# Filler matmuls on TensorE during the idle stretches of `project` and the opening of `attend`

A Trainium2 kernel in raw Bass, reviewed for correctness before it was run.

## The reference

~~~python
import numpy as np
import jax
import jax.numpy as jnp
def _softmax(x, axis=-1):
    return jax.nn.softmax(x, axis=axis)
def _gelu(x):
    return jax.nn.gelu(x, approximate=True)
def _silu(x):
    return jax.nn.silu(x)
def _sigmoid(x):
    return jax.nn.sigmoid(x)
def _layernorm(x, axis=-1, eps=1e-05):
    m = jnp.mean(x, axis=axis, keepdims=True)
    v = jnp.var(x, axis=axis, keepdims=True)
    return (x - m) / jnp.sqrt(v + eps)
def _scatter_add(tgt, idx, src, axis=0):
    return tgt.at[idx].add(src)
def _segment_sum(src, seg, n):
    return jax.ops.segment_sum(src, seg, n)
kernel_name = 'mk_macaron_d1_jaxref_r4_7463c1'
def setup_inputs(seed: int=0):
    np.random.seed(seed)
    _w = jnp.asarray
    def _L0_attn_setup():
        import jax, jax.numpy as jnp
        import numpy as np
        EMBED_DIM = 256
        NUM_HEADS = 16
        HEAD_DIM = EMBED_DIM // NUM_HEADS
        LAMBDA_ENTANGLE = 0.35
        key = jax.random.key(seed)
        ks = jax.random.split(key, 10)
        B, S, D = (2, 512, EMBED_DIM)
        init = 1.0 / np.sqrt(D)
        x = jax.random.normal(ks[0], (B, S, D), dtype=jnp.float32)
        Wq = jax.random.uniform(ks[1], (D, D), jnp.float32, -init, init)
        bq = jax.random.uniform(ks[2], (D,), jnp.float32, -init, init)
        Wk = jax.random.uniform(ks[3], (D, D), jnp.float32, -init, init)
        bk = jax.random.uniform(ks[4], (D,), jnp.float32, -init, init)
        Wv = jax.random.uniform(ks[5], (D, D), jnp.float32, -init, init)
        bv = jax.random.uniform(ks[6], (D,), jnp.float32, -init, init)
        Wo = jax.random.uniform(ks[7], (D, D), jnp.float32, -init, init)
        bo = jax.random.uniform(ks[8], (D,), jnp.float32, -init, init)
        J_attn = jax.random.normal(ks[9], (NUM_HEADS, HEAD_DIM, HEAD_DIM), dtype=jnp.float32) * 0.02
        lambda_attn = jnp.asarray(LAMBDA_ENTANGLE, dtype=jnp.float32)
        return {'x': x, 'Wq': Wq, 'bq': bq, 'Wk': Wk, 'bk': bk, 'Wv': Wv, 'bv': bv, 'Wo': Wo, 'bo': bo, 'J_attn': J_attn, 'lambda_attn': lambda_attn}
    _L0_attn_in = _L0_attn_setup()
    def _L0_ffn_setup():
        import math
        import jax, jax.numpy as jnp
        import numpy as np
        B, T, H = (4, 512, 256)
        E, K, F = (8, 2, 512)
        CAP_FACTOR = 1.25
        def _moe_forward(x, Wg, W_in, W_out):
            b, t, h = x.shape
            xf = x.reshape(-1, h)
            S = xf.shape[0]
            C = int(math.ceil(K * S / E * CAP_FACTOR))
            logits = xf @ Wg
            probs = jax.nn.softmax(logits, axis=-1)
            top_vals, top_idx = jax.lax.top_k(probs, K)
            flat_idx = top_idx.T.reshape(-1)
            onehot = jax.nn.one_hot(flat_idx, E, dtype=jnp.int32)
            cum = jnp.cumsum(onehot, axis=0) - 1
            loc = jnp.take_along_axis(cum, flat_idx[:, None], axis=1)[:, 0]
            loc = loc.reshape(K, S).T
            keep = loc < C
            gates = top_vals * keep.astype(top_vals.dtype)
            denom = jnp.maximum(gates.sum(-1, keepdims=True), 1e-09)
            gates = gates / denom
            loc_c = jnp.where(keep, loc, C)
            e_flat = top_idx.reshape(-1)
            l_flat = loc_c.reshape(-1)
            xk = jnp.broadcast_to(xf[:, None, :], (S, K, h)).reshape(-1, h)
            xk = jnp.where(keep.reshape(-1, 1), xk, 0.0)
            buf = jnp.zeros((E, C + 1, h), x.dtype).at[e_flat, l_flat].set(xk)
            inp = buf[:, :C]
            hid = jnp.einsum('ech,ehf->ecf', inp, W_in)
            a, g = jnp.split(hid, 2, axis=-1)
            hid = jax.nn.gelu(a, approximate=False) * g
            out_e = jnp.einsum('ecf,efh->ech', hid, W_out)
            out_pad = jnp.concatenate([out_e, jnp.zeros((E, 1, h), out_e.dtype)], axis=1)
            gathered = out_pad[e_flat, l_flat].reshape(S, K, h)
            y = (gathered * gates[..., None]).sum(axis=1)
            return y.reshape(b, t, h)
        key = jax.random.key(seed)
        k1, k2, k3, k4 = jax.random.split(key, 4)
        x = jax.random.normal(k1, (B, T, H), dtype=jnp.float32)
        Wg = jax.random.normal(k2, (H, E), dtype=jnp.float32) * 0.02
        W_in = jax.random.normal(k3, (E, H, 2 * F), dtype=jnp.float32) * (1.0 / math.sqrt(H))
        W_out = jax.random.normal(k4, (E, F, H), dtype=jnp.float32) * (1.0 / math.sqrt(F))
        return {'x': x, 'Wg': Wg, 'W_in': W_in, 'W_out': W_out}
    _L0_ffn_in = _L0_ffn_setup()
    _d = {'L0_attn_x': _L0_attn_in['x'], 'L0_attn_Wq': _L0_attn_in['Wq'], 'L0_attn_bq': _L0_attn_in['bq'], 'L0_attn_Wk': _L0_attn_in['Wk'], 'L0_attn_bk': _L0_attn_in['bk'], 'L0_attn_Wv': _L0_attn_in['Wv'], 'L0_attn_bv': _L0_attn_in['bv'], 'L0_attn_Wo': _L0_attn_in['Wo'], 'L0_attn_bo': _L0_attn_in['bo'], 'L0_attn_J_attn': _L0_attn_in['J_attn'], 'L0_attn_lambda_attn': _L0_attn_in['lambda_attn'], 'L0_ffn_Wg': _L0_ffn_in['Wg'], 'L0_ffn_W_in': _L0_ffn_in['W_in'], 'L0_ffn_W_out': _L0_ffn_in['W_out']}
    _x0 = _d['L0_attn_x']
    _d['L0_attn_x'] = jax.random.normal(jax.random.fold_in(jax.random.key(seed), 1), (4, 1024, 256), dtype=_x0.dtype)
    del _x0
    return _d
def reference(L0_attn_x, L0_attn_Wq, L0_attn_bq, L0_attn_Wk, L0_attn_bk, L0_attn_Wv, L0_attn_bv, L0_attn_Wo, L0_attn_bo, L0_attn_J_attn, L0_attn_lambda_attn, L0_ffn_Wg, L0_ffn_W_in, L0_ffn_W_out):
    def _L0_attn_ref(x, Wq, bq, Wk, bk, Wv, bv, Wo, bo, J_attn, lambda_attn):
        import jax, jax.numpy as jnp
        import numpy as np
        EMBED_DIM = 256
        NUM_HEADS = 16
        HEAD_DIM = EMBED_DIM // NUM_HEADS
        LAMBDA_ENTANGLE = 0.35
        B, S, D = x.shape
        H, Hd = (NUM_HEADS, HEAD_DIM)
        scale = jnp.sqrt(jnp.asarray(Hd, dtype=x.dtype))
        def heads(W, b):
            y = jnp.einsum('bsd,ed->bse', x, W) + b
            return y.reshape(B, S, H, Hd).transpose(0, 2, 1, 3)
        Q = heads(Wq, bq)
        K = heads(Wk, bk)
        V = heads(Wv, bv)
        scores = jnp.einsum('bhid,bhjd->bhij', Q, K) / scale
        QJ = jnp.einsum('bhid,hde->bhie', jnp.tanh(Q), J_attn)
        delta = jnp.einsum('bhie,bhje->bhij', QJ, jnp.tanh(K))
        scores = scores + lambda_attn * delta
        causal = jnp.triu(jnp.ones((S, S), dtype=bool), k=1)
        scores = jnp.where(causal, -jnp.inf, scores)
        probs = jax.nn.softmax(scores, axis=-1)
        out = jnp.einsum('bhij,bhjd->bhid', probs, V)
        out = out.transpose(0, 2, 1, 3).reshape(B, S, D)
        return jnp.einsum('bsd,ed->bse', out, Wo) + bo
    def _L0_ffn_ref(x, Wg, W_in, W_out):
        import math
        import jax, jax.numpy as jnp
        import numpy as np
        B, T, H = (4, 512, 256)
        E, K, F = (8, 2, 512)
        CAP_FACTOR = 1.25
        def _moe_forward(x, Wg, W_in, W_out):
            b, t, h = x.shape
            xf = x.reshape(-1, h)
            S = xf.shape[0]
            C = int(math.ceil(K * S / E * CAP_FACTOR))
            logits = xf @ Wg
            probs = jax.nn.softmax(logits, axis=-1)
            top_vals, top_idx = jax.lax.top_k(probs, K)
            flat_idx = top_idx.T.reshape(-1)
            onehot = jax.nn.one_hot(flat_idx, E, dtype=jnp.int32)
            cum = jnp.cumsum(onehot, axis=0) - 1
            loc = jnp.take_along_axis(cum, flat_idx[:, None], axis=1)[:, 0]
            loc = loc.reshape(K, S).T
            keep = loc < C
            gates = top_vals * keep.astype(top_vals.dtype)
            denom = jnp.maximum(gates.sum(-1, keepdims=True), 1e-09)
            gates = gates / denom
            loc_c = jnp.where(keep, loc, C)
            e_flat = top_idx.reshape(-1)
            l_flat = loc_c.reshape(-1)
            xk = jnp.broadcast_to(xf[:, None, :], (S, K, h)).reshape(-1, h)
            xk = jnp.where(keep.reshape(-1, 1), xk, 0.0)
            buf = jnp.zeros((E, C + 1, h), x.dtype).at[e_flat, l_flat].set(xk)
            inp = buf[:, :C]
            hid = jnp.einsum('ech,ehf->ecf', inp, W_in)
            a, g = jnp.split(hid, 2, axis=-1)
            hid = jax.nn.gelu(a, approximate=False) * g
            out_e = jnp.einsum('ecf,efh->ech', hid, W_out)
            out_pad = jnp.concatenate([out_e, jnp.zeros((E, 1, h), out_e.dtype)], axis=1)
            gathered = out_pad[e_flat, l_flat].reshape(S, K, h)
            y = (gathered * gates[..., None]).sum(axis=1)
            return y.reshape(b, t, h)
        return _moe_forward(x, Wg, W_in, W_out)
    x = L0_attn_x
    x = x + 0.5 * _L0_ffn_ref(_layernorm(x, axis=-1), L0_ffn_Wg, L0_ffn_W_in, L0_ffn_W_out)
    x = x + _L0_attn_ref(_layernorm(x, axis=-1), L0_attn_Wq, L0_attn_bq, L0_attn_Wk, L0_attn_bk, L0_attn_Wv, L0_attn_bv, L0_attn_Wo, L0_attn_bo, L0_attn_J_attn, L0_attn_lambda_attn)
    x = x + 0.5 * _L0_ffn_ref(_layernorm(x, axis=-1), L0_ffn_Wg, L0_ffn_W_in, L0_ffn_W_out)
    return x
_drawn_inputs = setup_inputs
def setup_inputs(seed=0):
    import zlib
    import numpy as np
    out = dict(_drawn_inputs(seed))
    spreads = {}
    factors = {'L0_attn_Wq': 2.742, 'L0_attn_bq': 31.771, 'L0_attn_bk': 64.0, 'L0_attn_J_attn': 23.214}
    for name, (base, spread) in spreads.items():
        noise = np.random.default_rng([zlib.crc32(name.encode()), seed]).standard_normal(out[name].shape)
        drawn = base * np.exp(spread * noise) if base else spread * noise
        out[name] = jnp.asarray(drawn.astype(out[name].dtype))
    for name, factor in factors.items():
        out[name] = (out[name] * factor).astype(out[name].dtype)
    return out
~~~

## The kernel before

This version passed the check below.

Parts that the change does not touch are left out, as marked.

~~~python
from contextlib import ExitStack
import concourse.bass as bass
from concourse import mybir
F32 = mybir.dt.float32
F32R = mybir.dt.float32r
BF16 = mybir.dt.bfloat16
I32 = mybir.dt.int32
ALU = mybir.AluOpType
ACT = mybir.ActivationFunctionType
AX = mybir.AxisListType
P = 128
BATCH, SEQ, D = 4, 1024, 256
TOK = BATCH * SEQ
NT = TOK // P
KD = D // P
EXP, TOPK, FF = 8, 2, 512
CAP = 1280
ST = CAP // P
KF = FF // P
NK = TOPK * NT
SLOTS = EXP * ST
ROW = 264
LN_EPS = 1e-5
CHUNKS = [(0, 512), (512, 512), (1024, 256)]
FIRST_CHUNKS = [(0, 256), (256, 512), (768, 512)]
SLOTS_IN = [0, 1, 2]
FIRST_SLOTS_IN = [2, 0, 1]
NUMBER0 = 64
APART = 32
class Kit:
# ... lines 31 to 40 left out
    def sb(self, name, shape, dt=F32, ctx=None):
        return (ctx or self.ctx).enter_context(self.nc.sbuf_tensor(name, shape, dt))
    def ps(self, name, shape, ctx=None, dt=F32):
        return (ctx or self.ctx).enter_context(self.nc.psum_tensor(f"{name}_psum", shape, dt))
# ... lines 45 to 48 left out
    def sems_until(self, ctx, prefix, names):
        some = [ctx.enter_context(self.nc.semaphore(f"{prefix}_{n}")) for n in names.split()]
# ... lines 51 to 56 left out
    def sem(self, name):
        return self.ctx.enter_context(self.nc.semaphore(name))
# ... lines 59 to 94 left out
MASKED = -1e38
HEADS, HD = 16, 16
GH = 4
NG = HEADS // GH
HP = 32
HV = HD + 1
PACK = 6 * HD
KT = SEQ // P
QC = 512
# ... lines 104 to 151 left out
NIN, NOUT = KD * 2 * FF, KF * D
FIRST_PARTS = 2
W_PARTS = [(z * NIN // 2, (z + 1) * NIN // 2) for z in range(2)] + [(NIN, NIN + NOUT)]
# ... lines 155 to 175 left out
EARLY_TILES = 6
# ... lines 177 to 183 left out
HEADS_K = P // HD
PER_LANE = HEADS_K * SEQ // P
# ... lines 186 to 202 left out
TAIL = NT - SEQ // P
IN_ATTENTION = TAIL - SEQ // P
def route(kit, c, r, x_dram, wg_dram, w_in_dram, w_out_dram, xn_dram, sum_dram, held, tail=None):
    nc, x, wg = kit.nc, c["x"], c["wg"]
    CH, G = 2, NT // 4
    U = NT // CH
    PIECES = 4
    N = NK // PIECES
    PARTS = [slice(0, U), slice(U, NT)] if r == 0 else [slice(0, U), slice(U, U + U // 2), slice(U + U // 2, NT)]
    H = G // 2
    with ExitStack() as ctx:
        sb = lambda n, s, dt=F32: kit.sb(f"r{r}_{n}", s, dt, ctx)
        ps = lambda n, s: kit.ps(f"r{r}_{n}", s, ctx)
        LATE = SLOTS - ST
# ... lines 217 to 247 left out
        if tail:
# ... lines 249 to 252 left out
            NY, PAIRS = len(y_at), SEQ // P // 2
            PER_HALF = PAIRS // 2
# ... lines 255 to 265 left out
        BY_ACT = (1, 2, 3) if r == 0 else (0, 1, 2, 3, 4, 5)
        BY_DVE = [g for g in range(G) if g not in BY_ACT]
# ... lines 268 to 484 left out
        def scalar(act):
# ... lines 486 to 491 left out
            def turned(g):
                act.wait_ge(tposed, g + 1)
                if g >= 2:
                    act.wait_ge(lgT_done, g // 2)
                nc.scalar.copy(xnT[g % 2][:], tp[g][:]).then_inc(xnT_ready, 1)
            def taken(h):
                act.wait_ge(lgT_done, h + 1)
# ... lines 499 to 566 left out
        def tensor(pe):
# ... lines 568 to 604 left out
            if tail:
# ... lines 606 to 609 left out
                for z in range(2):
                    nc.tensor.matmul(spread_ps[:, z, :], spreader[:], by_head[:, z * QC:(z + 1) * QC], start=True, stop=True).then_inc(spread, 1)
                for v in range(2, PAIRS + 1):
                    pair(v)
# ... lines 614 to 653 left out
            nc.tensor.matmul(rank_ps, c["ones_bf"][0:NK + 1, :], earlier[:].rearrange("p a e -> p (a e)"),
                             start=False, stop=True).then_inc(ranked, 1)
            pe.wait_ge(column_made, 1)
            pe.wait_ge(lane_made, 1)
# ... lines 658 to 671 left out
def experts(kit, c, r, w_in_dram, w_out_dram, xn_dram, sum_dram, held):
    nc = kit.nc
    with ExitStack() as ctx:
# ... lines 675 to 686 left out
        GATE_PARTS = 6
# ... lines 688 to 697 left out
        NC, NW = len(CHUNKS), len(W_PARTS)
# ... lines 699 to 745 left out
        def vector(dve):
# ... lines 747 to 760 left out
            def body(i, u, more, first=False):
# ... lines 762 to 783 left out
                def gates():
# ... lines 785 to 792 left out
                    dve.wait_ge(gate_parts, parts + 1)
                    nc.vector.tensor_scalar(both[:], both[:], 1e-9, 2.0, ALU.max, ALU.mult).then_inc(gate_parts, 1)
                    dve.wait_ge(gate_parts, parts + 4)
                    nc.vector.tensor_tensor(by_choice[0][:], by_choice[0][:], by_choice[1][:], ALU.add).then_inc(gate_parts, 1)
# ... lines 797 to 830 left out
        def scalar(act):
            act.sem_inc(hid_done, HID0)
            act.sem_inc(h_lo_done, HID0)
            def slots_hi(e, ci, chunks=CHUNKS):
                c0, n = chunks[ci]
                act.wait_ge(s_tposed, e * NC + ci + 1)
                nc.scalar.copy(s_hi[:, :, c0:c0 + n], tp[:, :, 0:n]).then_inc(s_hi_done, 1)
            def body(i, u, more, first=False):
                e = i * 2 + u
# ... lines 840 to 955 left out
PROJ_W = 3 * KD * D
U_HALF = QC // P
FIRST_LATER = SEQ // QC
ALL_HALVES = BATCH * SEQ // QC
# ... lines 960 to 978 left out
Q_HI, T_HI, Q_LO, T_LO, K_HI, TK_HI, K_LO, TK_LO = range(8)
HALF, OUTS = GH * HD, 2 * 16
# ... lines 981 to 993 left out
def load_projections(eng, proj):
    w, loaded = proj["w"], proj["in"]
    for m, name in enumerate(("WqT", "WkT", "WvT")):
        eng.dma_start(proj["raw"][:, m * KD * D:(m + 1) * KD * D].rearrange("p (k e) -> p k e", k=KD),
                      w[name].rearrange("(k p) e -> p k e", p=P)).then_inc(loaded, 16)
    eng.dma_start(proj["raw"][:, PROJ_W:].rearrange("p (g e) -> p g e", g=KD),
                  w["J"].rearrange("g p e -> p g e")).then_inc(loaded, 16)
    for m, name in enumerate(("bq", "bk")):
        for k in range(KD):
            eng.dma_start(proj["bias"][:, m, k:k + 1], w[name][k * P:(k + 1) * P].rearrange("(p o) -> p o", o=1)).then_inc(loaded, 16)
    eng.dma_start(proj["bv"][:], w["bv"].partition_broadcast(P)).then_inc(loaded, 16)
    eng.dma_start(proj["lam"][:], w["lam"].partition_broadcast(P)).then_inc(loaded, 16)
def load_group(eng, group, packs, v_dram, gi, sem):
    qp, kp, vg = group
    rows = packs.rearrange("n a (r j) c -> n (a r) (j c)", j=GH)[bass.ds(gi, 1), :, :]
    for t, to, at, n in ((qp, 0, 0, 4 * HD), (qp, 4 * HD, 0, 2 * HD), (kp, 0, 4 * HD, 2 * HD), (kp, 2 * HD, 4 * HD, 4 * HD)):
        eng.dma_start(t[to:to + n, :, :].rearrange("p j c -> p (j c)").bitcast(F32),
                      rows[:, at:at + n, :].rearrange("o p c -> (o p) c")).then_inc(sem, 16)
    eng.dma_start(vg[:].rearrange("p t h c -> p (t h c)"), v_dram[gi, :, :, :].rearrange("p t c -> p (t c)")).then_inc(sem, 16)
GROUP_LOADS = 5
def group_tiles(kit, ctx, u):
    return (kit.sb(f"a_qp{u}", [PACK + 1, GH, SEQ], F32R, ctx), kit.sb(f"a_kp{u}", [PACK + 1, GH, SEQ], F32R, ctx),
            kit.sb(f"a_vg{u}", [P, KT, GH, HV], F32, ctx))
def project(kit, c, passing, proj, sum_dram, packs, v_dram, group, group_in):
    nc, x = kit.nc, c["x"]
    U = QC // P
    with ExitStack() as ctx:
        sb = lambda n, s, dt=F32: kit.sb(f"q_{n}", s, dt, ctx)
        ps = lambda n, s: kit.ps(f"q_{n}", s, ctx)
        shift, rstd, vals, raw = proj["shift"], proj["rstd"], proj["vals"], proj["raw"]
        tmp = [sb(f"tmp{i}", [P, NT]) for i in range(4)]
        w_hi, w_lo, bias, bv, lam = (proj[n] for n in ("hi", "lo", "bias", "bv", "lam"))
        stage = [sb(f"stage{u}", [P, D]) for u in range(U)]
        x_hi, x_lo = ([sb(f"{n}{u}", [P, KD, QC], F32R) for u in range(2)] for n in ("x_hi", "x_lo"))
        full = {n: [sb(f"{n}{u}", [P, QC]) for u in range(KD)] for n in ("q", "tq", "t", "k", "tk")}
        tq_hi, tq_lo = ([proj[n], sb(f"{n}1", [P, QC], F32R)] for n in ("tq_hi", "tq_lo"))
        pack = [sb(f"pack{u}", [P, 8, QC], F32R) for u in range(KD)]
        tp = ps("tp", [P, KD, QC])
        y_ps = [ps(f"y{u}", [P, QC]) for u in range(2)]
        t_ps = [ps(f"t{u}", [P, QC]) for u in range(KD)]
        v_ps = [ps(f"v{u}", [P, QC]) for u in range(2)]
        (stats_done, v_ready, root_ready, root_done, normed, tposed, x_hi_done, x_lo_done,
         y_done, full_done, hi_done, lo_done, tq_rest, t_done, t_read, v_done, v_read, v_out, pool_lo) = kit.sems_until(
            passing, "q", "stats_done v_ready root_ready root_done normed tposed x_hi_done x_lo_done "
            "y_done full_done hi_done lo_done tq_rest t_done t_read v_done v_read v_out pool_lo")
        q_out, k_out = kit.sems_until(passing, "q_q_out", "0 1"), kit.sems_until(passing, "q_k_out", "0 1")
        proj["outs"] = [(out, OUTS + FIRST_LATER * OUTS) for out in q_out + k_out] + [(v_out, 16 + FIRST_LATER * NG * 16)]
        BT = NT // BATCH
        HALVES = range(FIRST_LATER)
        PIECES = [(0, U), (U, BT)] + [(b * BT, (b + 1) * BT) for b in range(1, BATCH)]
        with nc.Block() as block:
            @block.sync
            def _(sp):
# ... lines 1047 to 1057 left out
                for i in HALVES:
                    for g in range(KD):
# ... lines 1060 to 1062 left out
                        if last:
                            sp.wait_ge(v_read, (i + 1) * U + 2)
                            send_values(sp, v_dram, vals, i, v_out, range(NG // 2))
                        sp.wait_ge(lo_done, 2 + (i + 1) * 2 - (1 if g == 0 else 0))
                        send_pack(sp, packs, pack[g], i, g, slice(0, K_HI), q_out[g], (0,) if last else (0, 1))
                    if not last:
# ... lines 1069 to 1085 left out
            def _(dve):
                link = chain(kit, dve, "dve_step")
                def statistics(z):
                    dve.wait_ge(proj["x_in"][z], 16)
                    for t in range(*PIECES[z]):
                        tile_stats(nc, c, t).then_inc(stats_done, 1)
                def variances(t0, t1):
                    ts = slice(t0, t1)
                    dve.wait_ge(stats_done, t1)
                    variance_of(nc, link, c["stats"][:, ts, :], [a[:, ts] for a in tmp], root_ready)
                def deviations(t0, t1, done):
# ... lines 1097 to 1106 left out
                def x_rest(i, half):
                    dve.wait_ge(x_hi_done, i + 1)
                    nc.vector.tensor_tensor(x_lo[half][:], tp[:], x_hi[half][:].bitcast(F32), ALU.subtract).then_inc(x_lo_done, 1)
                def splits(i, g):
                    for n, (name, to) in enumerate((("q", pack[g][:, Q_HI, :]), ("tq", tq_hi[g][:]),
                                                    ("k", pack[g][:, K_HI, :]), ("tk", pack[g][:, TK_HI, :]))):
                        dve.wait_ge(full_done, 8 + i * 8 + g * 4 + n + 1)
                        if name in "qk":
                            kit.part(dve)
# ... lines 1116 to 1121 left out
                def tangents(i, g):
                    dve.wait_ge(t_done, i * 2 + g + 1)
                    dve.wait_ge(lo_done, i * 2 + 2)
                    nc.vector.tensor_scalar(full["t"][g][:], t_ps[g][:], lam[:, 0:1], None, ALU.mult).then_inc(t_read, 1)
                    dve.wait_ge(t_read, i * 2 + g + 1 + 2)
                    nc.vector.tensor_copy(pack[g][:, T_HI, :], full["t"][g][:]).then_inc(hi_done, 1)
                    dve.wait_ge(hi_done, i * 10 + g * 5 + 5)
                    nc.vector.tensor_tensor(pack[g][:, T_LO, :], full["t"][g][:], pack[g][:, T_HI, :].bitcast(F32),
                                            ALU.subtract).then_inc(lo_done, 1)
                def body():
                    for half in range(2):
# ... lines 1133 to 1164 left out
                x_rest(0, 0)
                nc.vector.tensor_scalar(proj["bias"][:, 2, :], proj["bias"][:, 0, :], 0.25, None, ALU.mult).then_inc(proj["split"], 1)
                statistics(1)
                variances(U, BT)
# ... lines 1169 to 1172 left out
            def _(act):
                def roots(t0, t1, done):
                    act.wait_ge(root_ready, done)
                    ts = slice(t0, t1)
                    nc.scalar.activation(rstd[:, ts], tmp[2][:, ts], ACT.Sqrt, scale=1.0 / D).then_inc(root_done, 1)
                def x_high(i, half):
                    act.wait_ge(tposed, i + 2)
                    nc.scalar.copy(x_hi[half][:], tp[:]).then_inc(x_hi_done, 1)
                def body():
                    for half in range(2):
                        i = half
                        for g in range(KD):
                            if g == 1 and i + 1 < FIRST_LATER:
                                x_high(i + 1, 1 - half)
                            for m in range(2):
# ... lines 1188 to 1194 left out
                                if m == 0:
                                    nc.scalar.activation(full["q"][g][:], y_ps[n % 2][:], ACT.Identity, bias=bias[:, 2, g:g + 1],
                                                         scale=0.25).then_inc(full_done, 1)
                                else:
                                    nc.scalar.activation(full["k"][g][:], y_ps[n % 2][:], ACT.Identity,
                                                         bias=bias[:, 1, g:g + 1]).then_inc(full_done, 1)
                                nc.scalar.activation(full[names[1]][g][:], y_ps[n % 2][:], ACT.Tanh,
                                                     bias=bias[:, m, g:g + 1]).then_inc(full_done, 1)
                def last_out(i):
                    act.wait_ge(v_read, (i + 1) * U + 2)
                    send_values(act, v_dram, vals, i, v_out, range(NG // 2, NG))
                    act.wait_ge(pool_lo, 6 + (i + 1) * 6 - 2)
                    act.wait_ge(lo_done, 2 + (i + 1) * 2)
                    send_pack(act, packs, pack[1], i, 1, slice(0, K_HI), q_out[1], (1,))
                roots(0, U, 1)
                act.wait_ge(proj["in"], proj["loads"] * 16)
                nc.scalar.copy(proj["hi"][:], raw[:]).then_inc(proj["split"], 1)
                x_high(0, 0)
                roots(U, BT, 2)
                body()
                roots(BT, NT, 3)
                last_out(FIRST_LATER - 1)
            @block.tensor
            def _(pe):
                pe.sem_inc(x_lo_done, 1)
                pe.sem_inc(v_read, 2)
                def split_product(out, terms, last_sem):
                    for z, (a, b) in enumerate(terms):
                        last = nc.tensor.matmul(out, a, b, start=(z == 0), stop=(z == len(terms) - 1))
                    last.then_inc(last_sem, 1)
                def transposes(i):
                    pe.wait_ge(x_lo_done, i + 1)
                    for u in range(U):
                        pe.wait_ge(normed, i * U + u + 1)
                        for k in range(KD):
                            last = nc.tensor.transpose(tp[:, k, u * P:(u + 1) * P], stage[u][:, k * P:(k + 1) * P], c["ident"][:])
                    last.then_inc(tposed, 1)
                def q_or_k(i, half, g, m):
                    n = g * 2 + m
                    if n >= 2:
                        pe.wait_ge(full_done, 8 + i * 8 + (n - 1) * 2)
                    else:
                        pe.wait_ge(full_done, 8 + i * 8)
                    split_product(y_ps[n % 2][:], [(wt(a, m, k, g * P, P), b[half][:, k, :]) for k in range(KD)
                                                   for a, b in ((w_hi, x_hi), (w_hi, x_lo), (w_lo, x_hi))], y_done)
                def tangents(i, g):
                    pe.wait_ge(tq_rest, 2 + i * 2 + g + 1)
                    pe.wait_ge(t_read, i * 2 + 2)
                    split_product(t_ps[g][:], [(jt(w_hi, g), tq_hi[g][:]), (jt(w_hi, g), tq_lo[g][:]),
                                               (jt(w_lo, g), tq_hi[g][:])], t_done)
                def values(i, half, u):
                    pe.wait_ge(v_read, i * U + u + 1)
                    split_product(v_ps[u % 2][:, 0:D], [(a[half][:, k, u * P:(u + 1) * P], wt(b, 2, k, 0, D)) for k in range(KD)
                                                        for a, b in ((x_hi, w_hi), (x_lo, w_hi), (x_hi, w_lo))], v_done)
                def body():
                    for half in range(2):
                        i = half
                        go_on = i + 1 < FIRST_LATER
                        first_products(i, half)
                        if go_on:
                            transposes(i + 1)
                        q_or_k(i, half, 1, 0)
                        tangents(i, 0)
                        q_or_k(i, half, 1, 1)
                        if go_on:
                            tangents(i, 1)
                        for u in range(U):
                            values(i, half, u)
                        if not go_on:
                            tangents(i, 1)
                def first_products(i, half):
                    pe.wait_ge(x_lo_done, i + 2)
                    q_or_k(i, half, 0, 0)
                    q_or_k(i, half, 0, 1)
                transposes(0)
                pe.wait_ge(proj["split"], 2)
                body()
EARLY = (BATCH - 1) * HEADS * 2
def last_tiles(kit, ctx):
    late = lambda n: [kit.sb(f"p_{n}{z}", [P, KD, QC], F32, ctx) for z in range(2)]
    return {"wo": kit.sb("p_wo", [P, KD, D], F32, ctx), "mean": late("mean"), "inv": late("inv"),
            "mean_third": late("mean_third"), "inv_third": late("inv_third"), "pad": kit.sb("p_pad", [P, 2 * P // 8], F32, ctx)}
def attend(kit, c, proj, sum_dram, packs, v_dram, o_dram, inv_dram, wo_dram, bo_dram, group, group_in):
    nc, x = kit.nc, c["x"]
    GROUPS = BATCH * NG
    NB = 3
    def diagonal(k0):
        return [(k0, 0, 0, QC, 0), (k0 + 3, 7 * P, 3 * P, P, P), (k0 + 1, 4 * P, P, 3 * P, 0)], [(k0 + 2, 0, 2 * P, 2 * P, 0)]
    A0, B0 = diagonal(0)
    A1, B1 = diagonal(4)
    full_pair = lambda k0: [(k0, 0, 0, QC, 0), (k0 + 1, QC, 0, QC, 0)]
    STEPS = [(0, A0), (0, B0), (1, full_pair(0)), (1, full_pair(2)), (1, A1), (1, B1)]
    WIDTH = [1024, 256, 1024, 1024, 1024, 256]
    NS = len(STEPS)
    UNITS = [(0, 0), (3, 0), (1, 0), (4, 0), (2, 0), (5, 0), (4, 1), (6, 0), (5, 1), (7, 0), (6, 1), (7, 1)]
    NU = len(UNITS)
    with ExitStack() as ctx:
# ... lines 1292 to 1315 left out
        NM = 3
# ... lines 1317 to 1329 left out
        NL = GROUP_LOADS
# ... lines 1331 to 1333 left out
        SHARE = [2] * (NS * GH)
        Q, PER_GROUP, LEAD, LAG = NS * GH, GH * NU, NU, 4
# ... lines 1336 to 1347 left out
        LATER = range(FIRST_LATER, ALL_HALVES)
        HOSTS = 2 * (len(LATER) - 1)
        INVERT_AT = [10, 12, 14, 16]
        assert len(INVERT_AT) * P == QC
        BO_FROM, BO_TILES = HOSTS + 1, NT // (GROUPS - HOSTS - 2) // 2
        IN_FIRST = {0: (("x", 0), ("x", 1), ("y", 0, 0), ("y", 0, 1), ("v", 0), ("v", 1), ("v", 2), ("v", 3), ("t", 0)),
                    8: (("y", 1, 0),), 12: (("y", 1, 1),), 40: (("t", 1),)}
        IN_GROUP = ({0: ("x", 0), 3: ("x", 1), 5: ("y", 0, 0), 6: ("y", 0, 1), 13: ("t", 0), 18: ("v", 0), 21: ("v", 1), 23: ("v", 2)},
# ... lines 1356 to 1358 left out
        def project_at(g, q):
# ... lines 1360 to 1362 left out
            return [what[:1] + (half_in(g),) + what[1:]] if what else []
        def first_events():
            some = []
            for at, event in enumerate(EVENTS[:after_units[PER_GROUP + LEAD]]):
# ... lines 1367 to 1369 left out
        ORDER = first_events()
        for g in range(GROUPS):
            for q in range(Q):
                ORDER += events(g, q) + project_at(g, q)
        def kind(event):
            return event[0] if type(event[0]) is str else "turn" if event[2] is None else "max"
        BANK, BEFORE, used = {}, {}, [(-NM, None)] * NM
# ... lines 1377 to 1387 left out
        with nc.Block() as block:
            @block.sync
            def _(sp):
# ... lines 1391 to 1400 left out
                def values_out(i):
                    sp.wait_ge(v_read, (i + 1 - FIRST_LATER) * U_HALF)
                    send_values(sp, v_dram, vals, i, v_out)
                def next_half(i):
                    sp.wait_ge(tposed, nth(i))
                    load_half(sp, xh, sum_dram, i, xh_in)
                def all_out(i):
                    sp.wait_ge(q_out, nth(i + 1) * OUTS)
                    sp.wait_ge(k_out, nth(i + 1) * OUTS)
                    sp.wait_ge(v_out, (i + 1 - FIRST_LATER) * NG * 16)
                for out, n in proj["outs"]:
                    sp.wait_ge(out, n)
# ... lines 1413 to 1480 left out
            def _(pool):
# ... lines 1482 to 1484 left out
                pool.sem_inc(made, 1)
                def split(i, g, some):
                    for z, (order, whole, hi, lo) in enumerate(some):
                        nc.gpsimd.tensor_copy(hi, whole).then_inc(high, 1)
# ... lines 1489 to 1491 left out
                def queries(i, g):
                    if nth(i, g):
                        pool.wait_ge(q_out, nth(i, g) * OUTS)
                    pool.wait_ge(full_done, nth(i, g) * 4 + 2)
                    split(i, g, ((0, full[1], tq_hi[:], tq_lo[:]), (1, full[0], pack[:, Q_HI, :], pack[:, Q_LO, :])))
                def keys(i, g):
                    if nth(i, g):
                        pool.wait_ge(k_out, nth(i, g) * OUTS)
                    pool.wait_ge(full_done, nth(i, g) * 4 + 4)
                    split(i, g, ((2, full[2], pack[:, K_HI, :], pack[:, K_LO, :]), (3, full[3], pack[:, TK_HI, :], pack[:, TK_LO, :])))
                def tangents(i, g):
# ... lines 1503 to 1524 left out
                rest_of_half(FIRST_LATER, 1)
                pool.wait_ge(low, nth(FIRST_LATER + 1) * 5)
                for u in range(1, NB):
                    link(nc.gpsimd.memset(kp[u][PACK:PACK + 1, :, :].bitcast(F32), 1.0))
# ... lines 1529 to 1552 left out
            def _(dve):
                dve.wait_ge(made, 1)
                dve.sem_inc(turned, 2)
                def norm(i):
                    if nth(i):
                        dve.wait_ge(xh_in, (i - FIRST_LATER) * 16)
                    for u in range(U_HALF):
                        t = i * U_HALF + u
# ... lines 1561 to 1563 left out
                def rest_of_x(i, k, at):
                    dve.wait_ge(x_hi_done, nth(i, k) + 1)
                    nc.vector.tensor_tensor(x_lo[:, k, :], m_ps[at][:], x_hi[:, k, :].bitcast(F32), ALU.subtract).then_inc(x_rest, 1)
                def add_bias(i, u, at):
                    if nth(i):
                        dve.wait_ge(v_out, (i - FIRST_LATER) * NG * 16)
                    else:
                        dve.wait_ge(*proj["outs"][-1])
                    dve.wait_ge(v_done, (i - FIRST_LATER) * U_HALF + u + 1)
                    nc.vector.tensor_tensor(vals[:, :, u, :, 0:HD], m_ps[at][:, 0:D].rearrange("p (g h c) -> p g h c", h=GH, c=HD),
                                            bv[:].rearrange("p (g h c) -> p g h c", h=GH, c=HD), ALU.add).then_inc(v_read, 1)
                def seen(n, h, z, at):
# ... lines 1576 to 1580 left out
                    if (qt + 1) * P == part * QC + width:
                        kit.part(dve)
                        nc.vector.tensor_tensor_reduce(products, products, c["mask"][:, QC - width:], 1.0, MASKED,
                                                       ALU.add, ALU.max, top).then_inc(max_read, 1)
                    else:
                        nc.vector.reduce_max(top, products, AX.X).then_inc(max_read, 1)
# ... lines 1587 to 1591 left out
                def add_out(t, at):
# ... lines 1593 to 1600 left out
                    dve.wait_ge(out_read, t + 1)
                    tile_stats(nc, c, t).then_inc(stats_done, 1)
                def step(some):
                    for event in some:
                        if kind(event) == "o":
# ... lines 1606 to 1610 left out
                        elif kind(event) == "t" and event[2] == KD - 1 and event[1] + 1 in LATER:
                            norm(event[1] + 1)
                def late(some):
                    for event in some:
                        if kind(event) == "x":
# ... lines 1616 to 1621 left out
                for g in range(GROUPS):
                    for q in range(Q):
# ... lines 1624 to 1626 left out
                        if g == GROUPS - NG and q in INVERT_AT:
                            dve.wait_ge(sums_in, 16)
                            some = sums[:, INVERT_AT.index(q) * P:(INVERT_AT.index(q) + 1) * P]
                            nc.vector.reciprocal(some, some).then_inc(inverted, 1)
                        if (g, q) == (GROUPS - 1, 4):
                            dve.wait_ge(sums_in, 2 * 16)
                            nc.vector.reciprocal(divisors, divisors).then_inc(inverted, 1)
                dve.wait_ge(stats_done, IN_ATTENTION)
            @block.scalar
            def _(act):
                act.sem_inc(mixed, 2)
                def negate(n, h):
# ... lines 1639 to 1641 left out
                    elif n:
                        act.wait_ge(row_in[h + 2], n * 16)
                    nc.scalar.activation(neg[h % 2], m_ps[bank((n, h, None))][0:KT, 0:P], ACT.Copy, scale=-1.0).then_inc(negated, 1)
                def row(n, h):
                    act.wait_ge(negated, n * GH + h + 1)
# ... lines 1647 to 1655 left out
                def queries_or_keys(i, g, m, at):
                    act.wait_ge(y_done, nth(i, g) * 2 + m + 1)
                    if m == 0:
                        if nth(i, g):
                            act.wait_ge(low, nth(i, g) * 5)
                        nc.scalar.activation(full[0], m_ps[at][:], ACT.Identity, bias=bias[:, 2, g:g + 1], scale=0.25).then_inc(full_done, 1)
                    else:
                        nc.scalar.activation(full[2], m_ps[at][:], ACT.Identity, bias=bias[:, 1, g:g + 1]).then_inc(full_done, 1)
                    nc.scalar.activation(full[2 * m + 1], m_ps[at][:], ACT.Tanh, bias=bias[:, m, g:g + 1]).then_inc(full_done, 1)
                def tangents(i, g, at):
                    act.wait_ge(t_done, nth(i, g) + 1)
                    act.wait_ge(low, nth(i, g) * 5 + 2)
                    nc.scalar.activation(full[1], m_ps[at][:], ACT.Copy, scale=lam[:, 0:1]).then_inc(t_full, 1)
                def high_of_x(i, k, at):
                    if nth(i):
                        act.wait_ge(y_done, nth(i) * 2)
                        act.wait_ge(v_done, (i - FIRST_LATER) * U_HALF)
                    act.wait_ge(tposed, nth(i, k) + 1)
                    nc.scalar.copy(x_hi[:, k, :], m_ps[at][:]).then_inc(x_hi_done, 1)
                def projected(some):
                    for event in some:
                        if kind(event) == "x":
# ... lines 1678 to 1682 left out
                def body(g, u):
                    for s in range(NS):
                        for j in range(GH):
# ... lines 1686 to 1689 left out
                            w = WIDTH[s]
                            nc.scalar.activation(wts[(u * NS + s) % 2][:, j, 0:w], s_ps[q % 2][:, 0:w], ACT.Exp).then_inc(weighed, 1)
                            if s == 2 and j == 3:
                                take(g, 0)
# ... lines 1694 to 1712 left out
            def _(pe):
                pe.sem_inc(weighed, 2)
                pe.sem_inc(o_taken, 1)
                def free_bank(event):
# ... lines 1717 to 1726 left out
                    elif what == "y":
                        pe.wait_ge(full_done, nth(*last[1:3]) * 4 + last[3] * 2 + 2)
                    elif what == "t":
                        pe.wait_ge(t_full, nth(*last[1:]) + 1)
                    elif what == "o":
                        pe.wait_ge(out_read, last[1] + 1)
                    else:
                        pe.wait_ge(v_read, (last[1] - FIRST_LATER) * U_HALF + last[2] + 1)
                def split_product(out, terms):
                    for z, (a, b) in enumerate(terms):
                        last = nc.tensor.matmul(out, a, b, start=(z == 0), stop=(z == len(terms) - 1))
                    return last
                def turn_x(i, k, at):
                    pe.wait_ge(normed, (i - FIRST_LATER + 1) * U_HALF)
                    for u in range(U_HALF):
                        last = nc.tensor.transpose(m_ps[at][:, u * P:(u + 1) * P], xh[:, u * D + k * P:u * D + (k + 1) * P], c["ident"][:])
# ... lines 1743 to 1763 left out
                def max_unit(n, h, z):
                    qt, part = UNITS[z]
                    if (h, z) == (0, 0):
                        pe.wait_ge(loaded[n % NB], (n // NB + 1) * NL * 16)
                    free_bank((n, h, z))
                    width = (qt + 1) * P - part * QC if part or qt < 4 else QC
                    stream = max(width, 2 * P)
                    nc.tensor.matmul(m_ps[bank((n, h, z))][:, 0:stream], qp[n % NB][0:PACK, h, qt * P:(qt + 1) * P],
                                     kp[n % NB][0:PACK, h, part * QC:part * QC + stream], start=True, stop=True).then_inc(maxed, 1)
                def turn(n, h):
                    pe.wait_ge(topped, n * GH + h + 1)
                    free_bank((n, h, None))
                    nc.tensor.transpose(m_ps[bank((n, h, None))][0:KT, 0:P], tops[h % 2][:], c["ident"][:]).then_inc(turned, 1)
                def ahead(some):
                    for event in some:
                        if kind(event) == "turn":
                            turn(*event[:2])
                        elif kind(event) == "max":
                            max_unit(*event)
                        else:
                            projected(event)
                def score(g, u, s, j):
                    ch, blocks = STEPS[s]
                    q = s * GH + j
                    if s == 0:
                        pe.wait_ge(row_in[j], (g + 1) * 16)
                    pe.wait_ge(weighed, g * NS * GH + q + 1)
                    for kt, col, q0, w, lead in blocks:
                        at = ch * QC + q0
                        last = nc.tensor.matmul(s_ps[q % 2][:, col - lead:col + w], kp[u][:, j, kt * P:(kt + 1) * P],
                                                qp[u][:, j, at - lead:at + w], start=True, stop=True)
                    last.then_inc(scored, 1)
                def mix(g, u, s, blocks, done):
                    ch = STEPS[s][0]
                    for kt, col, q0, w, lead in blocks:
                        if kt == 0:
                            pe.wait_ge(o_taken, 1 + g * 2 + ch)
                        if kt // 4 == ch:
                            pe.wait_ge(cleared, g * clears[NS] + clears[s + 1])
                        for j in range(GH):
                            pe.wait_ge(weighed, 2 + g * NS * GH + s * GH + j + 1)
                            last = nc.tensor.matmul(o_ps[j * HP:j * HP + HV, q0:q0 + w], vg[u][:, kt, j, :],
                                                    wts[(u * NS + s) % 2][:, j, col:col + w], start=(kt == 0),
                                                    stop=(kt == ch * 4 + 2), skip_group_check=True)
                    if done:
                        last.then_inc(mixed, 1)
                def body(g, u):
                    if g == 1:
                        pe.wait_ge(made, 2)
                    for s in range(NS):
                        for j in range(GH):
                            q = s * GH + j
                            to_come = events(g, q)
                            ahead(to_come[:1])
                            score(g, u, s, j)
                            ahead(to_come[1:2])
                            if s:
                                blocks = STEPS[s - 1][1]
                                when = {1: (3,), 2: (1, 3), 3: (2, 3)}[len(blocks)]
                                part = {j_: blocks[n:n + 1] if n + 1 < len(when) else blocks[n:] for n, j_ in enumerate(when)}.get(j)
                                if part:
                                    mix(g, u, s - 1, part, j == 3)
                            ahead(to_come[2:])
                            ahead(project_at(g, q))
                    mix(g, u, NS - 1, STEPS[NS - 1][1], True)
                ahead(first_events())
                pe.wait_ge(blank, 1)
                groups(body)
    return {**tail, "o_dram": o_dram, "inv_dram": inv_dram}
def program(nc, x, w, out):
    with ExitStack() as ctx:
        kit = Kit(nc, ctx)
        c = constants(kit)
        scratch = lambda name, shape: nc.dram_tensor(name, shape, F32, kind="Internal").ap()
        xn_dram = scratch("normalized", (TOK, ROW))
        sum_dram = scratch("sums", (TOK, D))
        packs = scratch("packs", (BATCH * NG, 8, GH * HD, SEQ))
        v_dram = scratch("values", (BATCH * NG, P, KT, GH * HV))
        o_dram = scratch("attended", (BATCH * NG, P, SEQ))
        inv_dram = scratch("inverse_sums", (P, QC))
        def mixture(r, to_dram, tail=None):
            with ExitStack() as both:
                held = expert_weights(kit, both, r)
                routing = route(kit, c, r, x, w["Wg"], w["W_in"], w["W_out"], xn_dram, to_dram, held, tail)
                mixing = experts(kit, c, r, w["W_in"], w["W_out"], xn_dram, to_dram, held)
                with nc.Block(no_gpsimd_drain=True) as block:
                    @block.sync
# ... lines 1851 to 1885 left out
_NAMES = ["Wg", "W_in", "W_out", "WqT", "WkT", "WvT", "WoT", "bq", "bk", "bv", "bo", "J", "lam"]
def kernel(**inputs):
# ... lines 1888 to 1906 left out
    dram = {n: nc.dram_tensor(f"in_{n}", v.shape, mybir.dt.from_np(v.dtype), kind="ExternalInput").ap() for n, v in arrays.items()}
    out = nc.dram_tensor("out", (TOK, D), F32, kind="ExternalOutput").ap()
# ... lines 1909 to 1912 left out
~~~

## The change

The change keeps TensorE active through the waits at the start, middle and end of the projection block and before the first attention scores, so that its clock gate stays released. `keep_running` multiplies the identity by itself into the first 128 columns of a PSUM tile that holds nothing live: `v_ps[1]`, `tp[:, 0, :]` or `s_ps[0]`. Extra waits on existing semaphores space the fillers across each idle stretch. No result is meant to change.

~~~diff
--- before.py
+++ after.py
@@ -1013,8 +1013,11 @@
 GROUP_LOADS = 5
 def group_tiles(kit, ctx, u):
     return (kit.sb(f"a_qp{u}", [PACK + 1, GH, SEQ], F32R, ctx), kit.sb(f"a_kp{u}", [PACK + 1, GH, SEQ], F32R, ctx),
             kit.sb(f"a_vg{u}", [P, KT, GH, HV], F32, ctx))
+def keep_running(pe, c, out, n):
+    for _ in range(n):
+        pe.matmul(out[:, 0:P], c["ident"][:], c["ident"][:], start=True, stop=True)
 def project(kit, c, passing, proj, sum_dram, packs, v_dram, group, group_in):
     nc, x = kit.nc, c["x"]
     U = QC // P
     with ExitStack() as ctx:
@@ -1217,8 +1220,10 @@
             @block.tensor
             def _(pe):
                 pe.sem_inc(x_lo_done, 1)
                 pe.sem_inc(v_read, 2)
+                run = lambda out, n: keep_running(nc.tensor, c, out, n)
+                no_values_yet, no_x_left = v_ps[1][:], tp[:, 0, :]
                 def split_product(out, terms, last_sem):
                     for z, (a, b) in enumerate(terms):
                         last = nc.tensor.matmul(out, a, b, start=(z == 0), stop=(z == len(terms) - 1))
                     last.then_inc(last_sem, 1)
@@ -1253,21 +1258,39 @@
                         first_products(i, half)
                         if go_on:
                             transposes(i + 1)
                         q_or_k(i, half, 1, 0)
+                        run(no_values_yet if go_on else no_x_left, 4)
                         tangents(i, 0)
                         q_or_k(i, half, 1, 1)
+                        pe.wait_ge(x_lo_done, 3)
                         if go_on:
+                            run(no_x_left, 4)
+                            pe.wait_ge(full_done, 8 + i * 8 + 6)
+                            run(no_x_left, 5)
                             tangents(i, 1)
                         for u in range(U):
+                            if u == 2:
+                                run(no_x_left, 6 if go_on else 12)
                             values(i, half, u)
                         if not go_on:
                             tangents(i, 1)
+                    run(no_x_left, 8)
+                    pe.wait_ge(lo_done, 2 + FIRST_LATER * 2)
+                    run(no_x_left, 8)
                 def first_products(i, half):
                     pe.wait_ge(x_lo_done, i + 2)
                     q_or_k(i, half, 0, 0)
                     q_or_k(i, half, 0, 1)
+                run(no_values_yet, 16)
+                pe.wait_ge(stats_done, U)
+                run(no_values_yet, 2)
+                pe.wait_ge(root_ready, 1)
+                run(no_values_yet, 4)
                 transposes(0)
+                run(no_values_yet, 5)
+                pe.wait_ge(x_hi_done, 1)
+                run(no_values_yet, 4)
                 pe.wait_ge(proj["split"], 2)
                 body()
 EARLY = (BATCH - 1) * HEADS * 2
 def last_tiles(kit, ctx):
@@ -1781,8 +1804,22 @@
                         elif kind(event) == "max":
                             max_unit(*event)
                         else:
                             projected(event)
+                run = lambda n: keep_running(nc.tensor, c, s_ps[0][:], n)
+                def ahead_of_scores(some):
+                    run(6)
+                    for event, after in zip(some, some[1:] + [None]):
+                        ahead([event])
+                        if kind(event) == "max":
+                            run(1)
+                        elif kind(event) == "x" and kind(after) != "x":
+                            run(5)
+                        elif after == (0, 0, 0):
+                            run(10)
+                            for n in (1, 2, 3):
+                                pe.wait_ge(loaded[0], n * 16)
+                                run(3)
                 def score(g, u, s, j):
                     ch, blocks = STEPS[s]
                     q = s * GH + j
                     if s == 0:
@@ -1825,9 +1862,9 @@
                                     mix(g, u, s - 1, part, j == 3)
                             ahead(to_come[2:])
                             ahead(project_at(g, q))
                     mix(g, u, NS - 1, STEPS[NS - 1][1], True)
-                ahead(first_events())
+                ahead_of_scores(first_events())
                 pe.wait_ge(blank, 1)
                 groups(body)
     return {**tail, "o_dram": o_dram, "inv_dram": inv_dram}
 def program(nc, x, w, out):
~~~

## The check

The check is the build for the chip, then a run in the instruction-level simulator with its race detector on. The run must end, and the outputs must be finite and agree with the reference within bounds. The ways it can end:

A. it passes
B. a data race: two accesses to the same memory (SBUF, PSUM or DRAM) that nothing orders, a PSUM bank conflict among them
C. a semaphore race: a wait that different increments can meet, or an increment or clear that is not ordered with a wait and can change what the wait sees
D. deadlock or hang: instructions wait on each other for ever, whether the build finds the cycle, the simulator stops, or the run times out
E. NaN or inf turns up in an output or on the way
F. wrong values: finite, but they differ from the reference by more than the check allows
G. a read of memory that was never written or still holds another tile's data, or an access out of bounds
H. the build refuses the kernel: no space, an operand or instruction that the hardware rules do not allow, or a check of the builder such as low-precision accumulation
I. the chip stops the program with an error

## The review, before the run

**PSUM `v_ps[1]` (`no_values_yet`).** Fillers go there before `transposes(0)`, around the `x_hi_done` wait, and once in trip i = 0 before `tangents(0, 0)`. The first real writer is `values(0, 0, 1)`, later on the same engine, with `start=True`. DVE reads the bank only after `v_done`. Safe.

**PSUM `tp[:, 0, :]` (`no_x_left`).** ACT reads it in `x_high`, and DVE reads it in `x_rest`.
- In trip 0 the first filler follows `pe.wait_ge(x_lo_done, 3)`. The count is 1 from PE's own `sem_inc`, 1 from `x_rest(0)` and 1 from `x_rest(1)`.
- `x_rest` itself waits on `x_hi_done`, so 3 means both readers have finished.
- In trip 1 the early filler follows `first_products(1)`, which already waited for 3.
- `FIRST_LATER` is 2, so no `transposes(2)` refills the tile. Safe.

**PSUM `s_ps[0]`.** All fillers run inside `ahead_of_scores`, before the first `score`. The visible first events write `m_ps`, and ACT reads `s_ps` only after `scored`. `blank` most plausibly covers `o_ps`, whose rows 17 to 31 of each quadrant no matmul writes. All score columns are written, so `s_ps` needs no blanking. Probably safe.

**Accumulation bits.** Each filler uses `start=True, stop=True` in a bank with no open group. By the Trainium skill's PSUM page, `first_mm` clears bits over that bank only, so neighbouring groups are untouched.

**Deadlock.**
- `stats_done` ≥ 4 and `root_ready` ≥ 1 come from DVE work that precedes the transposes.
- `x_hi_done` ≥ 1 follows `transposes(0)`.
- `full_done` ≥ 14 is the g = 1, m = 0 pair, whose product is already issued.
- `lo_done` ≥ 6 is the final total, and the last `tangents(1, 1)` matmul is issued before it.
- The wait `x_lo_done` ≥ 3 now precedes `tangents(0, 1)`. It would hang if DVE runs `x_rest(1)` after its own `tangents(0, 1)`. That order is in omitted lines. ACT runs `x_high(1)` at the start of g = 1, so an earlier `x_rest` is likely.
- The `loaded[0]` waits need less than the 80 that `max_unit(0, 0, 0)` needs straight after, so they cannot hang.

**Semaphore meaning.** `stats_done`, `root_ready` and `x_hi_done` each appear to be raised by one in-order engine. `x_lo_done` is waited on at its final value. These are unambiguous.

The new `pe.wait_ge(loaded[0], n * 16)` for n = 1, 2, 3 is different. `load_group` issues five DMAs: four `dma_start(t[to:to + n...` copies and one for `vg`. All end in `.then_inc(sem, 16)` on the same semaphore, with no wait between them, so the total is 80.

A wait for 16, 32 or 48 names no particular load. Any of the five, or a mix of their per-engine increments, can meet it. The Trainium skill's DMA page says completion is not FIFO per issuing engine, and that two DMAs in flight on one semaphore can satisfy a partial count between them.

The existing wait on this semaphore, `(n // NB + 1) * NL * 16`, takes the full count. Other visible code also uses totals or splits semaphores: `proj["loads"] * 16`, `proj["x_in"][z]`, `row_in[j]`, and `q_out`/`k_out` by index. The fillers read no loaded data, so values would be right, but a detector that judges waits by which increments can satisfy them objects to the wait itself.

**Numerics, types and shapes.** `c["ident"]` already serves the fp32 transposes, and the output is 128 fp32 columns within one bank. Fillers feed no result. `after == (0, 0, 0)` matches the first max event, which follows a `"t"` event, so the paced branch does run.

The place that deserves the least trust is the loop over `loaded[0]` in `ahead_of_scores`. It would be harmless only if the detector treats the five loads as completing in order.

Chances: A 34%, B 4%, C 51%, D 7%, E 1%, F 1%, G 1%, H 1%, I 0%.

Forecast: C

## The result

The version failed with a semaphore race.

~~~text
SemaphoreRace: PE (I-10467) waits for semaphore $167 a_loaded_0 >= 16, which can be met by SP (I-5477) (incremented it to 16) and also by SP (I-5481) (incremented it to 80): on hardware the wait may pass after either.
~~~

## The repair

A later version passed the same check. Against the failing version:

~~~diff
--- before.py
+++ after.py
@@ -1809,22 +1809,19 @@
                 def ahead_of_scores(some):
                     run(6)
                     for event, after in zip(some, some[1:] + [None]):
                         ahead([event])
                         if kind(event) == "max":
                             run(1)
                         elif kind(event) == "x" and kind(after) != "x":
                             run(5)
                         elif after == (0, 0, 0):
-                            run(10)
-                            for n in (1, 2, 3):
-                                pe.wait_ge(loaded[0], n * 16)
-                                run(3)
+                            run(20)
                 def score(g, u, s, j):
                     ch, blocks = STEPS[s]
                     q = s * GH + j
                     if s == 0:
                         pe.wait_ge(row_in[j], (g + 1) * 16)
                     pe.wait_ge(weighed, g * NS * GH + q + 1)
                     for kt, col, q0, w, lead in blocks:
                         at = ch * QC + q0
                         last = nc.tensor.matmul(s_ps[q % 2][:, col - lead:col + w], kp[u][:, j, kt * P:(kt + 1) * P],
~~~

## Why

The fault is the paced loop in `ahead_of_scores`:

`for n in (1, 2, 3):`
`pe.wait_ge(loaded[0], n * 16)`
`run(3)`

`loaded[0]` is the semaphore that the tool calls `a_loaded_0`. It counts the loads into one of the `NB` group slots, here the first. `load_group` starts four copies into `qp` and `kp` in a loop that ends in `.then_inc(sem, 16)`, and a fifth into `vg` on the same `sem`. Nothing waits between them. `GROUP_LOADS = 5`, so the full count is 5 × 16 = 80.

The tool names two increments by SP: I-5477, which took the count to 16, and I-5481, which took it to 80. The span of five consecutive numbers and a last value of 80 fit the five loads of one group. On that reading, the simulated run raised the count as 16, 32, 48, 64, 80.

That does not fix which increments the wait sees on the chip: each load's 16 is posted piecewise by DMA engines that finish independently. The first 16 increments can be a mix from several loads, and the detector also takes the own 16 of the load that came fifth here as able to meet `>= 16`. The wait for n = 1 can therefore be met by different increments. The message says this: it "can be met by SP (I-5477) (incremented it to 16) and also by SP (I-5481) (incremented it to 80)". The waits for 32 and 48 are partial counts of the same kind. The message names only the first, so it does not show whether they would be reported separately.

The wait that already stood in `max_unit`, `pe.wait_ge(loaded[n % NB], (n // NB + 1) * NL * 16)`, asks for the whole 80 on its first use. As long as no later group's loads into that slot have been started, that can be met only when all five loads have finished, in whatever order. The version before the change used that wait and passed.

The repair deletes the `for` line, the partial wait and `run(3)`. Removing the three partial waits is the cure. After it, the visible PE code waits on `loaded[0]` only at a full group count, so no part of the first group's loads can satisfy that wait. The race itself is gone, and the check is not merely silenced.

Replacing `run(10)` by `run(20)` has nothing to do with the race. It makes up for the nine fillers lost with the loop: 10 + 3 × 3 = 19 before, 20 after. What is lost is the pacing, because the fillers now run in one burst and no longer follow the arrival of the loads. Whether the clock gate stays open as well that way is not shown.

The printed repair leaves the other new waits alone: `x_lo_done`, `full_done`, `lo_done`, `stats_done`, `root_ready` and `x_hi_done`. The repaired version passed with them, so the check raised nothing against them or against the filler targets in `v_ps[1]`, `tp` and `s_ps[0]`.

Pacing by single loads could use one semaphore for each load. That variant was not run.

## On a chip

By the visible code, the race would do no harm to values on a chip: the guarded fillers read only `c["ident"]` and write `s_ps[0]` before any score uses it, and `max_unit` still waits for all 80 before it reads `qp` or `kp`. An early pass would only move the fillers in time. The same partial wait in front of a read of loaded data would be dangerous, since the Trainium skill's DMA page says that an intermediate count does not tell which bytes have landed and that completion is not FIFO per issuing engine.

## The review in hindsight

The review was right. The deciding step was to count the increments behind `loaded[0]`: five DMAs in `load_group`, 16 each on one semaphore, no wait between them, against waits for 16, 32 and 48. It concluded that "A wait for 16, 32 or 48 names no particular load", which is what the tool reported for 16, and set this beside the full-count wait in `max_unit`.

It also kept two questions apart: the values would be right, and the wait itself is still ambiguous. That separation led to C instead of A or F. Its statement that the paced branch does run is borne out by the message, which comes from that wait. Its judgements on the PSUM banks and the remaining new waits, some of them given only as likely, agree with the repaired version, which passed with those filler targets and waits unchanged.

## What to carry to other kernels

When several DMAs in flight add to one semaphore, wait only for the total of all of them; a partial count names no particular transfer, because the transfers in flight can fill it between them. Check this even when the wait guards nothing but timing, since the race detector judges which increments can meet the wait, not what the instructions behind it read. To pace work by separate arrivals, give each transfer its own semaphore; otherwise issue a fixed amount of filler and keep the full-count wait.
